# A change to a kernel

A Trainium2 kernel in raw Bass for eight cores. Each change is traced through the code before it is run; then its result is given, and at the end why.

## The inputs

The reference program's inputs, by name, type and shape, before any split over the cores:

~~~text
L0_attn_hidden_states: float32 [4, 2048, 4096]
L0_attn_Wq: float32 [4096, 4096]
L0_attn_Wk: float32 [4096, 1024]
L0_attn_Wv: float32 [4096, 1024]
L0_attn_Wo: float32 [4096, 4096]
L0_ffn_gate_qweight: int32 [4096, 1376]
L0_ffn_gate_scales: float32 [32, 11008]
L0_ffn_gate_qzeros: int32 [32, 1376]
L0_ffn_up_qweight: int32 [4096, 1376]
L0_ffn_up_scales: float32 [32, 11008]
L0_ffn_up_qzeros: int32 [32, 1376]
L0_ffn_down_qweight: int32 [11008, 512]
L0_ffn_down_scales: float32 [86, 4096]
L0_ffn_down_qzeros: int32 [86, 512]
~~~

## The kernel

This version passes the check below. Parts that the changes do not touch are left out, as marked.

~~~python
import numpy as np
from contextlib import ExitStack
import concourse.bass as bass
import concourse.mybir as mybir
from concourse.bass_utils import run_bass_kernel_spmd
F32 = mybir.dt.float32
BF16 = mybir.dt.bfloat16
I32 = mybir.dt.int32
I16 = mybir.dt.int16
ALU = mybir.AluOpType
AF = mybir.ActivationFunctionType
AX = mybir.AxisListType
# ... lines 13 to 17 left out
GN = 16.0
THETA = 10000.0
EPS = 1e-5
NEG = -30000.0
SCALE = float(1.0 / np.sqrt(np.float64(D)))
GROUPS = ([("V", 0, False), ("K", 0, False), ("K", 1, False), ("V", 1, False),
# ... lines 24 to 26 left out
TILES = ([(g, t) for t0 in (0, 4) for g in (0, 1) for t in range(t0, t0 + 4)]
         + [(g, t) for g in range(2, len(GROUPS)) for t in range(8)])
NT = len(TILES)
RING = 13
TILES += [(g, t) for g in range(len(GROUPS), len(GROUPS) + 8) for t in range(8)]
K_LIST = [i for i in range(NT) if GROUPS[TILES[i][0]][0] == "K"]
V_LIST = [i for i in range(NT) if GROUPS[TILES[i][0]][0] == "V"]
Q_LIST = [i for i in range(NT) if GROUPS[TILES[i][0]][0] == "Q"]
E_LIST = [i for i in range(NT) if GROUPS[TILES[i][0]][0] != "V"]
KT_LIST = [i for i in K_LIST if GROUPS[TILES[i][0]][2] or TILES[i][1] == 7]
KN = {i: n for n, i in enumerate(K_LIST)}
VN = {i: n for n, i in enumerate(V_LIST)}
QN = {i: n for n, i in enumerate(Q_LIST)}
EN = {i: n for n, i in enumerate(E_LIST)}
KTN = {i: n for n, i in enumerate(KT_LIST)}
BN = {i: n + 1 for n, i in enumerate(i for i in range(NT) if i not in QN)}
NB = len(BN)
ST_SLOT = {i: 15 + n if n < 8 else i + 1 for n, i in enumerate(V_LIST[:16])}
NG = len(GROUPS) + 8
NLY = 11
GU = ([(f, h) for h in range(2) for f in range(2)]
      + [(f, h) for f in range(2, NF) for h in range(2)])
UO = {fh: u for u, fh in enumerate(GU)}
# ... lines 50 to 63 left out
HP = [(0, 8), (8, 16), (16, 24), (24, 32), (32, 35), (35, 40), (40, 48), (48, 51), (51, 56), (56, 64),
      (64, 72), (72, 80), (80, 86)]
def ring_use(n):
    return n // RING + (1 if n % RING >= 8 else 0)
# ... lines 68 to 73 left out
def build_program():
    nc = bass.Bass("TRN2", target_bir_lowering=False)
    es = ExitStack()
    def din(name, shape, dty):
        return nc.dram_tensor(name, shape, dty, kind="ExternalInput").ap()
    def dint(name, shape, dty):
        return nc.dram_tensor(name, shape, dty, kind="Internal").ap()
    x_pre = din("x_pre", [2, 128, 32, 512], F32)
    x_main = din("x_main", [2, 128, 32, 512], F32)
    x_res = din("x_res", [8, 8, 128, 512], F32)
    wqkv = din("wqkv", [12, 128, 32, 512], F32)
    wo_t = din("wo_t", [8, 128, 32, 512], F32)
    pk_t = din("pk_t", [NF, 128, 2, 33, 16], I32)
    ss_t = din("ss_t", [NF, 128, 2, 128], F32)
# ... lines 88 to 94 stand in the diff
    c_cos = din("c_cos", [128, 9, 64], F32)
    c_sin = din("c_sin", [128, 9, 64], F32)
    out = nc.dram_tensor("out", [M, 4096], F32, kind="ExternalOutput").ap()
    e_sp = dint("e_sp", [2, 2, 8, 512], F32)
    o_sp = dint("o_sp", [7, 2, 128, 4, 512], BF16)
# ... lines 100 to 102 left out
    BASE = 16512
    XT, RG, R2, WW = BASE, BASE + 65536, BASE + 118784, BASE + 184320
    def sb(name, shape, dty, off):
        return nc.alloc_sbuf_tensor_at(name, shape, dty, offset=off)
# ... lines 107 to 120 left out
    ring = [sb(f"ring{i}", [128, 4, 512], BF16, RG + 4096 * i) for i in range(RING)]
    ly = ([sb(f"ly{i}", [128, 512], F32, R2 + 58368 + 2048 * i) for i in range(3)]
          + [sb(f"ly{i}", [128, 512], F32, WW + 23808 + 2048 * (i - 3)) for i in range(3, 5)]
          + [sb(f"ly{i}", [128, 512], F32, RG + 40960 + 2048 * (i - 5)) for i in range(5, NLY)])
# ... lines 125 to 130 left out
    eG = sb("eG", [128, 8, 512], BF16, R2 + 25088)
# ... lines 132 to 143 left out
    ws = [sb(f"ws{i}", [128, 66, 128], BF16, R2 + 16896 * i) for i in range(3)]
    ws.append(sb("ws3", [128, 66, 128], BF16, RG))
    pk = [sb(f"pk{i}", [128, 2, 33, 16], I32, R2 + 50688 + 4224 * i) for i in range(2)]
    wd = [sb(f"wd{i}", [128, 4, 8, 128], BF16, R2 + 35840 + 8192 * i) for i in range(3)]
    wd.append(sb("wd3", [128, 4, 8, 128], BF16, WW + 6912))
# ... lines 149 to 155 stand in the diff
    el = sb("el", [128, 2, 2, 4, 8], F32, WW + 3072)
    stat = sb("stat", [128, 6, 2, 4], F32, WW + 3584)
    skTh = sb("skTh", [128, 8, 64], BF16, WW + 3840)
    vh = sb("vh", [128, 2, 512], BF16, WW + 4864)
    cos = sb("cos", [128, 9, 64], F32, WW + 6912)
    sin = sb("sin", [128, 9, 64], F32, WW + 9216)
    sqr = [sb(f"sqr{i}", [128, 512], BF16, WW + 11520 + 1024 * i) for i in range(2)]
# ... lines 163 to 168 stand in the diff
    junk2 = [sb(f"junk2{i}", [128, 512], BF16, WW + 19712 + 1024 * i) for i in range(4)]
    Y = [sb(f"Y{i}", [128, 512], F32, WW + 15616 + 2048 * i) for i in range(4)]
    ss = [sb(f"ss{i}", [128, 2, 128], F32, WW + 3840 + 1024 * i) for i in range(2)]
    hst = [sb(f"hst{i}", [128, 512], BF16, WW + 6912 + 1024 * i) for i in range(4)]
    SG = [sb(f"SG{i}", [128, 512], F32, WW + 11520 + 2048 * i) for i in range(2)]
    dss = [sb(f"dss{i}", [128, 7, 128], BF16, WW + 19712 + 1792 * i) for i in range(2)]
    X1 = ([sb(f"X1{i}", [128, 512], F32, WW + 15616 + 2048 * i) for i in range(2)]
          + [sb(f"X1{i}", [128, 512], F32, WW + 23808 + 2048 * (i - 2)) for i in range(2, 4)])
    st = sb("st", [128, 2, 8, 8], F32, WW + 27904)
    lnp = [sb(f"lnp{i}", [128, 8, 7], F32, WW + 3072 + 256 * i) for i in range(2)]
    ps = es.enter_context(nc.psum_tensor("ps", [128, 8, 512], F32))
    def bank(i):
        return ps[:, i, :]
# ... lines 182 to 189 stand in the diff
    pe_T, pe_S, pe_PB, pe_VB, pe_O = (sem(n) for n in ("pe_T", "pe_S", "pe_PB", "pe_VB", "pe_O"))
# ... lines 191 to 196 stand in the diff
    dv_dpk, dv_wd, dv_y2, dv_st2, dv_out = (sem(n) for n in ("dv_dpk", "dv_wd", "dv_y2", "dv_st2", "dv_out"))
    ac_step, ac_e, ac_l, ac_enG, ac_G = (sem(n) for n in ("ac_step", "ac_e", "ac_l", "ac_enG", "ac_G"))
    ac_se, ac_qT, ac_PTp, ac_Sb = (sem(n) for n in ("ac_se", "ac_qT", "ac_PTp", "ac_Sb"))
    ac_O, ac_sq, ac_row, ac_te, ac_sg, ac_x1, ac_sq2, ac_out = (
        sem(n) for n in ("ac_O", "ac_sq", "ac_row", "ac_te", "ac_sg", "ac_x1", "ac_sq2", "ac_out"))
    ac_st, ac_st2 = sem("ac_st"), sem("ac_st2")
    d_c, d_cb = sem("d_c"), sem("d_cb")
    d_xp = [sem(f"d_xp{i}") for i in range(8)]
    d_xq = [sem(f"d_xq{i}") for i in range(4)]
    d_xm1 = [sem(f"d_xm1{i}") for i in range(8)]
    d_ring = [sem(f"d_ring{i}") for i in range(RING)]
    d_elst, d_el = sem("d_elst"), [sem(f"d_el{i}") for i in range(4)]
    d_ost = [sem("d_ost0"), sem("d_ost1")]
    d_oT = [sem("d_oT0"), sem("d_oT1")]
    d_xr = [sem("d_xr0"), sem("d_xr1")]
    d_yst = [sem(f"d_yst{i}") for i in range(4)]
# ... lines 213 to 219 stand in the diff
    d_out0, d_out1 = sem("d_out0"), sem("d_out1")
    def hb_at(k0, k1):
        b, at = (0, 0) if k0 < 35 else ((1, 35) if k0 < 51 else (2, 51))
        return hb[b][:, k0 - at:k1 - at, :]
    def kind(i):
        return GROUPS[TILES[i][0]][0] if 0 <= i < NT else None
# ... lines 226 to 229 left out
    def tok(i):
        return TILES[i][1]
    def el_before(i):
        kv = col(i)
        if tok(i) == 0:
            return el[:, 0, kv // 4, kv % 4, 7:8]
# ... lines 236 to 248 stand in the diff
            for j in range(4 * c, 4 * c + 4):
                if i >= NT:
                    x = oT[tt // 4][:, c, tt % 4, (j % 4) * 128:(j % 4 + 1) * 128]
                else:
                    x = (xt if main(i) else xp)[tt // 4][:, j, (tt % 4) * 128:(tt % 4 + 1) * 128]
                mm = t.matmul(bank(b), x, w_[:, j % 4, :], start=(j == 0), stop=(j == 31))
            return mm
        def dense(i):
            g, tt = TILES[i]
# ... lines 258 to 266 stand in the diff
                if tt == 0:
                    n = 8 * g + c
                    t.wait_ge(d_ring[n % RING], 16 * ring_use(n))
                if i == 32:
                    t.wait_ge(d_xp[c], 32)
                elif i == 36:
                    t.wait_ge(d_xm1[c], 32)
                if i in (NT, NT + 4) and c == 0:
                    t.wait_ge(d_oT[tt // 4], 112)
                if NT <= i < NT + 8 and c == 7:
                    t.wait_ge(ac_O, 57 + tt)
                mm = dense_mm(i, c, i % 2)
                if i >= 8 * NG - 4 and c % 2 == 0:
                    row_quarter(4 * (i - 8 * NG + 4) + c // 2)
                if c == 7:
                    mm.then_inc(pe_dense, 1)
                elif tt == 7:
                    mm.then_inc(pe_w, 1)
        def key_transposes(i):
            n = KTN[i]
            src = ko if main(i) else None
            t.wait_ge(d_cb, 64)
# ... lines 289 to 291 left out
            if main(i):
                t.wait_ge(dv_ko, KN[i] + 1)
# ... lines 294 to 296 left out
            for h in range(4):
                mm = t.transpose(TBb[:, 512 + h * 128:512 + (h + 1) * 128],
                                 sqr[i % 2][:, h * 128:(h + 1) * 128], ident[:])
                if src is not None:
                    mm = t.transpose(TBb[:, h * 128:(h + 1) * 128],
                                     src[:, tok(i), h * 128:(h + 1) * 128], ident[:])
            mm.then_inc(pe_KT, 1)
        def state_sum(i):
            n, tt = VN[i], tok(i)
            t.wait_ge(dv_ko, n + 1)
            t.wait_ge(ac_G, 4)
            t.wait_ge(dv_bank, BN[i])
# ... lines 309 to 311 left out
            for h in range(4):
                mm = t.matmul(ps[:, 6, h * 128:(h + 1) * 128], ko_p[:, tt, h * 128:(h + 1) * 128],
                              v_[:, h * 128:(h + 1) * 128], start=True, stop=True)
            mm.then_inc(pe_D, 1)
        def q_transposes(i):
# ... lines 317 to 322 left out
            for h in range(4):
                mm = t.transpose(TBb[:, 512 + h * 128:512 + (h + 1) * 128],
                                 sqr[i % 2][:, h * 128:(h + 1) * 128], ident[:])
            for h in range(4):
                mm = t.transpose(TBb[:, h * 128:(h + 1) * 128],
                                 qtr[i % 2][:, h * 128:(h + 1) * 128], ident[:])
            mm.then_inc(pe_T, 1)
        def scores(i):
            n, tt = QN[i], tok(i)
            if n % 32 == 0:
                t.wait_ge(dv_halo, col(i) // 4 + 1)
                t.wait_ge(ac_G, 16 + 8 * (col(i) // 4 + 1))
# ... lines 335 to 339 left out
            for h in range(4):
                mm = t.matmul(ps[:, 3 + h // 2, (h % 2) * 192:(h % 2 + 1) * 192],
                              sqT[n % 2][:, h * 128:(h + 1) * 128],
                              skT[:, col(i) % 4, tt * 128:tt * 128 + 192], start=True, stop=True)
            mm.then_inc(pe_S, 1)
        def weights_T(i):
# ... lines 346 to 348 left out
            for h in range(4):
                mm = t.matmul(ps[:, 5, h * 128:(h + 1) * 128], Pm[n % 2][:, h, 128:256], ident[:],
                              start=False, stop=True, skip_group_check=True)
            mm.then_inc(pe_PB, 1)
            for h in range(4):
                mm = t.matmul(ps[:, 6, h * 64:(h + 1) * 64], Pm[n % 2][:, h, 0:128], ident[:, 0:64],
                              start=True, stop=True)
            if tt < 7:
                if n // 8 * 7 + tt:
                    t.wait_ge(dv_T, n // 8 * 7 + tt)
                mm = t.matmul(ps[:, 4, 384:512], ko[:, tt, kv * 128:(kv + 1) * 128],
                              vv[:, tt, kv * 128:(kv + 1) * 128], start=True, stop=True)
            mm.then_inc(pe_VB, 1)
# ... lines 362 to 372 left out
        def post(i):
            if kind(i - 4) == "Q":
                outputs(i - 4)
            if kind(i - 3) == "Q":
                weights_T(i - 3)
            if kind(i - 2) == "Q":
# ... lines 379 to 385 left out
            if kind(i - 1) == "K" and i > 12:
                gsum(i - 1)
            if kind(i - 1) == "Q":
                q_transposes(i - 1)
        def row_quarter(n):
# ... lines 391 to 397 left out
            for j in range(8):
                mm = t.transpose(tb[:, j * 128:(j + 1) * 128],
                                 xrow[r % 4][:].rearrange("t a b -> t (a b)")
                                 .rearrange("t (p j) -> t j p", j=32)[:, 8 * q + j, :], ident[:])
            mm.then_inc(pe_x1, 1)
        for c in range(8):
            t.wait_ge(d_xp[c], 16)
            t.wait_ge(d_xm1[c], 16)
            for i in range(8):
                if i == 4:
                    t.wait_ge(d_ring[(8 + c) % RING], 16)
                mm = dense_mm(i, c, i)
                if c == 7:
                    mm.then_inc(pe_dense, 1)
        for c in range(8):
            if c % 2 == 0:
                t.wait_ge(d_xq[c // 2], 16)
            for i in range(8, 12):
                if c == 0:
                    t.wait_ge(dv_bank, BN[i - 8])
                mm = dense_mm(i, c, i - 8)
# ... lines 419 to 431 stand in the diff
            b = 2 * ((u + 1) % 4)
            t.wait_ge(dv_ws, f + 1)
            if u < 3:
                t.wait_ge(dv_te, (8, 15, 16)[u])
                t.wait_ge(ac_te, (8, 15, 16)[u])
            elif u == 3:
                t.wait_ge(dv_bank, NB + 64)
            for mat in range(2):
# ... lines 440 to 444 left out
                for kt in range(32):
                    if u == 0 and kt % 4 == 2:
                        row_quarter(16 + 8 * mat + kt // 4)
                    mm = t.matmul(bank(b + mat), ws[f % 4][:, mat * 33 + kt, :], x1T[half][:, kt, :],
                                  start=(kt == 0), stop=(kt == 31))
                mm.then_inc(pe_gu, 1)
        def down_mm(G, tt, c, kt):
            return t.matmul(bank(down_bank(G, tt)), hb_at(kt, kt + 1)[:, 0, tt * 128:(tt + 1) * 128],
                            wd[(11 * G + c) % 4][:, :, kt - CH[c][0], :], start=(kt == 0), stop=(kt == NF - 1))
        for G in range(16):
            for c, (k0, k1) in enumerate(CH):
                q = 11 * G + c
                if G == 15 and c >= 8:
                    continue
                t.wait_ge(d_wd[q % 4], 16 * (q // 4 + 1))
                for kt in range(k0, k1):
# ... lines 461 to 467 stand in the diff
                        elif kt == 0:
                            t.wait_ge(dv_y2, 4 * (G - 2) + tt + 1)
                        mm = down_mm(G, tt, c, kt)
                        if kt == NF - 1:
                            mm.then_inc(pe_dn, 1)
                        elif kt == k1 - 1 and tt == 3:
                            mm.then_inc(pe_wd, 1)
        for tt in range(4):
            for c in range(8, 11):
# ... lines 477 to 479 left out
                for kt in range(*CH[c]):
                    mm = down_mm(15, tt, c, kt)
            mm.then_inc(pe_dn, 1)
    def dve_program(v):
        step = Count()
        def heads(b):
            return bank(b).rearrange("p (h d) -> p h d", h=4)
        def stat_of(what, i):
            return stat[:, what, i % 2, :]
        def negmax(i):
            v.wait_ge(pe_dense, i + 1)
            return v.tensor_reduce(out=stat_of(0, i), in_=heads(bank_of(i)), axis=AX.X, op=ALU.max, negate=True)
        def rope_products(i):
            Ab, Bb = (A_m, B_m) if main(i) else (A_p, B_p)
            tt = tok(i) if main(i) else 8
            src = heads(bank_of(i))
# ... lines 496 to 502 stand in the diff
                                   op0=ALU.mult, op1=ALU.mult)
            return v.tensor_tensor(out=dst[:, :, 64:128], in0=src[:, :, 0:64], in1=sn, op=ALU.mult)
        def rope_sum(i):
            Ab, Bb = (A_m, B_m) if main(i) else (A_p, B_p)
            return v.tensor_tensor(out=sqr[i % 2][:], in0=Ab[:], in1=Bb[:], op=ALU.add)
        def k_front(i):
            if i not in KTN:
                negmax(i).then_inc(dv_nm, 1)
                return
            negmax(i)
            if KTN[i]:
                v.wait_ge(dv_sk, KTN[i])
            rope_products(i).then_inc(dv_nm, 1)
        def k_gate(i):
            if i in KTN:
                n = KTN[i]
                if n >= 2:
                    v.wait_ge(pe_KT, n - 1)
                v.wait_ge(dv_nm, EN[i] + 1)
                rope_sum(i).then_inc(dv_sk, 1)
# ... lines 523 to 528 stand in the diff
            v.reciprocal(out=stat_of(2, i), in_=stat_of(1, i)).then_inc(dv_step, 1)
            step.next()
            v.wait_ge(ac_enG, n + 1)
            v.wait_ge(dv_step, step.n)
            dst = ko if main(i) else ko_p
            if 8 <= n < 16:
                v.wait_ge(pe_D, n - 7)
            for h in range(4):
                s = slice(h * 128, (h + 1) * 128)
                ins = v.scalar_tensor_tensor(out=dst[:, tok(i), s], in0=ek[i % 2][:, s],
                                             scalar=stat[:, 2, i % 2, h:h + 1], in1=ga[i % 2][:, s],
                                             op0=ALU.mult, op1=ALU.mult)
            ins.then_inc(dv_ko, 1)
        def k_evac(i):
# ... lines 543 to 546 left out
            if main(i):
                v.tensor_copy(out=koT[:, :, tok(i) * 128:(tok(i) + 1) * 128], in_=dec)
                v.tensor_copy(out=skT[:, :, 64 + tok(i) * 128:64 + (tok(i) + 1) * 128],
# ... lines 550 to 558 left out
        def v_evac(i):
            n, tt = VN[i], tok(i)
            v.wait_ge(pe_dense, i + 1)
            if main(i):
                if n == 24:
                    v.wait_ge(pe_O, 32)
                dst = vv[:, tt, :]
            elif tt == 7:
                dst = vh[:, n // 8, :]
            else:
                if n >= 8:
                    v.wait_ge(pe_D, n - 1)
                dst = vr[n if n < 8 else n % 2][:]
            v.tensor_scalar(out=dst, in0=bank(bank_of(i)), scalar1=0.5, scalar2=0.0,
                            op0=ALU.mult, op1=ALU.add).then_inc(dv_bank, 1)
        def pre_state(i):
# ... lines 575 to 581 left out
            for h in range(4):
                ins = v.scalar_tensor_tensor(out=Ts[:, kc * 4 + h, :], in0=Ts[:, kc * 4 + h, :],
# ... lines 584 to 586 left out
            ins.then_inc(dv_Tp, 1)
        def s_mask(i):
# ... lines 589 to 593 left out
            for b in range(2):
                ins = v.scalar_tensor_tensor(
                    out=sws[:, 2 * b:2 * b + 2, :].rearrange("p h c -> p (h c)"),
                    in0=ps[:, 3 + b, 0:384], scalar=SCALE, in1=mk[:], op0=ALU.mult, op1=ALU.add)
            ins.then_inc(dv_step, 1)
# ... lines 599 to 603 left out
        def s_norm(i):
# ... lines 605 to 608 left out
            for h in range(4):
                ins = v.tensor_scalar(out=Pm[n % 2][:, h, 64:256], in0=Pm[n % 2][:, h, 64:256],
                                      scalar1=stat[:, 5, i % 2, h:h + 1], scalar2=0.0,
                                      op0=ALU.mult, op1=ALU.add)
            ins.then_inc(dv_P, 1)
# ... lines 614 to 621 left out
        def q_sum(i):
            n = QN[i]
            if n >= 2:
                v.wait_ge(pe_T, n - 1)
            v.wait_ge(dv_nm, EN[i] + 1)
            rope_sum(i).then_inc(dv_sq, 1)
        def q_norm(i):
            n = QN[i]
            kv = col(i) % 4
            v.wait_ge(ac_e, EN[i] + 1)
            v.reciprocal(out=stat_of(2, i), in_=stat_of(1, i)).then_inc(dv_step, 1)
            v.wait_ge(dv_step, step.next())
            v.wait_ge(ac_G, 16 + 8 * (col(i) // 4 + 1))
            for h in range(4):
                s = slice(h * 128, (h + 1) * 128)
                ins = v.scalar_tensor_tensor(out=qtr[i % 2][:, s], in0=ek[i % 2][:, s],
                                             scalar=stat[:, 2, i % 2, h:h + 1],
                                             in1=eG[:, tok(i), kv * 128:(kv + 1) * 128],
                                             op0=ALU.mult, op1=ALU.mult)
            ins.then_inc(dv_q, 1)
        def state(i):
# ... lines 643 to 646 left out
            if tok(i):
                v.wait_ge(dv_T, n // 8 * 7 + tok(i))
# ... lines 649 to 652 left out
        def q_slot(i):
            at = None
            if kind(i - 2) == "Q":
                at = s_mask(i - 2)
            if kind(i) == "Q":
# ... lines 658 to 660 left out
            if kind(i) == "Q":
                if QN[i]:
                    v.wait_ge(dv_sq, QN[i])
                rope_products(i).then_inc(dv_nm, 1)
            if kind(i - 3) == "Q":
# ... lines 666 to 668 left out
            if kind(i) == "Q":
                q_sum(i)
                q_norm(i)
            if kind(i - 3) == "Q" and tok(i - 3) < 7:
                state(i - 3)
        v_evac(0)
        v_evac(1)
        v_evac(2)
# ... lines 677 to 691 stand in the diff
        for i in range(12, NT):
            if kind(i) == "V":
                v_evac(i)
            if kind(i) == "K":
                k_front(i)
            q_slot(i)
            if kind(i - 1) == "K" and i > 12:
# ... lines 699 to 704 stand in the diff
                if ST_SLOT[k] == i:
                    pre_state(k)
            if i == 34:
                v.wait_ge(d_cb, 64)
                halo(0)
                for b in range(2):
                    ins = v.memset(Pm[b][:, :, 0:64], 0.0)
            if i == 84:
                halo(1)
        def dq(f, p):
            b, z = f % 4, f % 2
            w16 = ws[b][:].bitcast(I16)
            if p < 4:
# ... lines 718 to 725 left out
                ins = v.tensor_scalar(out=w16[:, :, p * 32:(p + 1) * 32],
# ... lines 727 to 729 left out
                if p == 3:
                    ins.then_inc(dv_pk, 1)
            elif p < 6:
                m = p - 4
                v.wait_ge(dv_pk, f + 1)
                v.tensor_tensor(out=w16[:, m * 33:m * 33 + 32, :], in0=w16[:, m * 33:m * 33 + 32, :],
                                in1=w16[:, m * 33 + 32, :].unsqueeze(1).broadcast_to([128, 32, 128]),
                                op=ALU.subtract).then_inc(dv_step, 1)
                step.next()
            else:
# ... lines 740 to 743 left out
                ins = v.tensor_tensor(out=ws[b][:, j0:j0 + 16, :], in0=w16[:, j0:j0 + 16, :],
                                      in1=ss[z][:, m, :].unsqueeze(1).broadcast_to([128, 16, 128]),
                                      op=ALU.mult)
                if p == 9:
                    ins.then_inc(dv_ws, 1)
# ... lines 749 to 758 left out
        def row_pieces(r):
# ... lines 760 to 762 left out
            for g in (0, 2, 4, 5, 6):
                n = 7 * r + g
                v.wait_ge(d_ly[n % NLY], 16 * (n // NLY + 1))
                ins = v.tensor_scalar(out=xrow[r % 4][:, 4 * g:4 * g + 4, :].rearrange("p a b -> p (a b)"),
                                      in0=ly[n % NLY][:], scalar1=lnp[0][:, r, 2:3],
                                      scalar2=lnp[0][:, r, 4:5], op0=ALU.add, op1=ALU.mult)
            ins.then_inc(dv_row, 1)
# ... lines 770 to 775 left out
        for b in range(2):
            ins = v.memset(lnp[b][:, :, 6:7], EPS)
        ins.then_inc(dv_eps, 1)
        for w in range(64):
            i = NT + w
            if w < 4:
                q_slot(i)
            v.wait_ge(pe_dense, i + 1)
            v.wait_ge(d_xr[w % 2], 16 * (w // 2 + 1))
            if w >= 4:
                v.wait_ge(d_yst[w % 4], 16 * (w // 4))
# ... lines 787 to 793 stand in the diff
                v.wait_ge(ac_O, 64)
                v.wait_ge(d_ost[0], 16 * 28)
                v.wait_ge(d_ost[1], 16 * 28)
            if 8 <= w < 28:
# ... lines 798 to 805 left out
        def h_mult(u):
# ... lines 807 to 810 left out
            v.tensor_tensor(out=hst[u % 4][:], in0=bank(2 * ((u + 1) % 4) + 1), in1=SG[u % 2][:],
                            op=ALU.mult).then_inc(dv_h, 1)
        def dq_down(k):
# ... lines 814 to 821 left out
            for p in range(4):
                ins = v.tensor_scalar(out=w16[:, :, p * 32:(p + 1) * 32], in0=dpk[b][:].bitcast(I16),
                                      scalar1=4 * p, scalar2=15,
                                      op0=ALU.logical_shift_right, op1=ALU.bitwise_and)
            ins.then_inc(dv_dpk, 1)
            v.wait_ge(dv_dpk, k + 1)
            for s, (k0, k1) in enumerate(SEG):
                ins = v.tensor_tensor(out=w16[:, k0:k1, :], in0=w16[:, k0:k1, :],
                                      in1=w16[:, 86 + s, :].unsqueeze(1).broadcast_to([128, k1 - k0, 128]),
                                      op=ALU.subtract)
            ins.then_inc(dv_step, 1)
            v.wait_ge(dv_step, step.next())
            v.wait_ge(d_dss[b], 16 * (k // 2 + 1))
            for s, (k0, k1) in enumerate(SEG):
                ins = v.tensor_tensor(out=wst[:, k0:k1, :], in0=w16[:, k0:k1, :],
                                      in1=dss[b][:, s, :].unsqueeze(1).broadcast_to([128, k1 - k0, 128]),
                                      op=ALU.mult)
            ins.then_inc(dv_wd, 1)
# ... lines 840 to 861 left out
        for z in range(64):
            G, tt = z // 4, z % 4
# ... lines 864 to 867 left out
            v.tensor_tensor(out=yrow[tt][:, 512 * (G % 8):512 * (G % 8) + 512], in0=bank(down_bank(G, tt)),
                            in1=X1[tt][:], op=ALU.add).then_inc(dv_y2, 1)
            if G == 15:
                row_var(1, 4 + tt, dv_st2, ac_sq2)
                out_rows(4 + tt)
            elif z == 31:
                for r in range(4):
                    row_var(1, r, dv_st2, ac_sq2)
# ... lines 876 to 892 stand in the diff
            a.wait_ge(ac_step, step.next())
# ... lines 894 to 911 stand in the diff
            if n < 56:
                if n >= 2:
                    a.wait_ge(d_ost[n % 2], 16 * (n // 2))
                dst = ost[n % 2][:]
            else:
                if tt >= 4:
                    a.wait_ge(pe_dense, NT)
                dst = oT[tt // 4][:, 7, tt % 4, :]
            a.activation(out=dst, in_=bank(7), func=AF.Copy).then_inc(ac_O, 1)
        def q_evac(i):
            n = QN[i]
            a.wait_ge(pe_T, n + 1)
            if n >= 2:
                a.wait_ge(pe_S, n - 1)
            a.activation(out=sqT[n % 2][:], in_=TBb[:, 512:1024], func=AF.Copy)
            if n >= 3:
                a.wait_ge(pe_O, n - 2)
            a.activation(out=qT[n % 3][:], in_=TBb[:, 0:512], func=AF.Copy).then_inc(ac_qT, 1)
        def s_exps(i):
# ... lines 931 to 934 left out
            for h in range(4):
                ins = a.activation(out=Pm[n % 2][:, h, 64:256], in_=sws[:, h, :], func=AF.Exp,
                                   bias=stat[:, 3, i % 2, h:h + 1], scale=1.0,
                                   accum_out=stat[:, 4, i % 2, h:h + 1])
            ins.then_inc(ac_se, 1)
        def prev_evac(i):
# ... lines 941 to 944 left out
            a.activation(out=PTp[n % 2][:], in_=ps[:, 6, 0:256].rearrange("p (h q) -> p h q", h=4),
                         func=AF.Copy).then_inc(ac_PTp, 1)
        def state_bf(i):
# ... lines 948 to 953 left out
            if tok(i):
                a.wait_ge(dv_T, n // 8 * 7 + tok(i))
            a.activation(out=Sb[n % 2][:], in_=Ts[:, kv, :], func=AF.Identity,
                         scale=el_before(i)).then_inc(ac_Sb, 1)
        def q_slot(i):
            if kind(i - 4) == "Q":
                o_evac(i - 4)
            if kind(i - 1) == "Q":
                q_evac(i - 1)
            if kind(i - 2) == "Q":
                s_exps(i - 2)
            if kind(i) == "Q":
                exps(i)
            if kind(i - 3) == "Q":
# ... lines 968 to 986 stand in the diff
                a.wait_ge(done, k - 1)
            a.activation(out=junk[k % 2][:], in_=src, func=AF.Identity, scale=1.0 / HID,
                         accum_out=st[:, 0, r, g:g + 1])
            a.activation(out=junk[2 + k % 2][:], in_=src, func=AF.Square, scale=1.0 / 64,
                         accum_out=st[:, 1, r, g:g + 1]).then_inc(done, 1)
        def row_std(p, r, var, done):
            z = lnp[p]
            a.wait_ge(var, r + 1)
            a.activation(out=z[:, r, 4:5], in_=z[:, r, 3:4], func=AF.Ln, bias=z[:, r, 6:7],
                         scale=1.0).then_inc(ac_step, 1)
            a.wait_ge(ac_step, step.next())
            a.activation(out=z[:, r, 4:5], in_=z[:, r, 4:5], func=AF.Exp, scale=-0.5).then_inc(ac_step, 1)
            a.wait_ge(ac_step, step.next())
            a.activation(out=z[:, r, 5:6], in_=z[:, r, 2:3], func=AF.Identity,
                         scale=z[:, r, 4:5]).then_inc(done, 1)
        def row_pieces(r):
# ... lines 1003 to 1005 left out
            for g in (1, 3, 7):
                n = 7 * r + g
                if g < 7:
                    a.wait_ge(d_ly[n % NLY], 16 * (n // NLY + 1))
                ins = a.activation(out=xrow[r % 4][:, 4 * g:4 * g + 4, :].rearrange("p a b -> p (a b)"),
                                   in_=Y[r % 4][:] if g == 7 else ly[n % NLY][:], func=AF.Identity,
                                   scale=lnp[0][:, r, 4:5], bias=lnp[0][:, r, 5:6])
            ins.then_inc(ac_row, 1)
        def row_evac(r):
            for q in (1, 3):
                a.wait_ge(pe_x1, 4 * r + q + 1)
                a.activation(out=x1T[r // 4][:, 8 * q:8 * q + 8, r % 4 * 128:(r % 4 + 1) * 128],
                             in_=ps[:, 4 + q, :].bitcast(BF16).rearrange("p (j t) -> p j t", j=8),
                             func=AF.Copy).then_inc(ac_te, 1)
        for w in range(64):
            if w < 4:
                q_slot(NT + w)
            a.wait_ge(dv_bank, NB + w + 1)
            sums(Y[w % 4][:], junk, w, w % 8, w // 8, ac_sq)
# ... lines 1025 to 1033 left out
        for u in range(len(GU)):
# ... lines 1035 to 1037 left out
            a.activation(out=SG[u % 2][:], in_=bank(2 * ((u + 1) % 4)), func=AF.Silu).then_inc(ac_sg, 1)
        def residual(z):
            G, tt = z // 4, z % 4
            r = 4 * (G // 8) + tt
            a.wait_ge(d_x1[tt], 16 * (G + 1))
            a.activation(out=X1[tt][:], in_=X1[tt][:], func=AF.Identity,
                         scale=lnp[0][:, r, 4:5], bias=lnp[0][:, r, 5:6]).then_inc(ac_x1, 1)
        def out_rows(r):
            row_std(1, r, dv_st2, ac_st2)
            a.wait_ge(ac_st2, r + 1)
            for j in range(2, 4):
                y_ = yrow[r % 4][:, 1024 * j:1024 * j + 1024]
                a.activation(out=y_, in_=y_, func=AF.Identity, scale=lnp[1][:, r, 4:5],
# ... lines 1051 to 1053 left out
        for z in range(64):
            G, tt = z // 4, z % 4
            a.wait_ge(dv_y2, z + 1)
            sums(yrow[tt][:, 512 * (G % 8):512 * (G % 8) + 512], junk2, z, 4 * (G // 8) + tt, G % 8, ac_sq2)
            if G < 15:
                residual(z + 4)
            if G == 15:
                out_rows(4 + tt)
            elif z == 31:
                for r in range(4):
                    out_rows(r)
    def pool_program(g):
        def w_chunk(n):
            c = n % 8
            if n >= 8 + RING:
                g.wait_ge(pe_w if (n - RING) % 8 < 7 else pe_dense, w_freed(n - RING))
            g.dma_start(out=ring[n % RING][:] if n >= 8 else first_w[c][:],
                        in_=(wqkv[SLAB_OF[n // 8]] if n < NT else wo_t[n // 8 - 16])[:, 4 * c:4 * c + 4, :]
                        ).then_inc(d_ring[n % RING] if n >= 8 else d_xm1[c], 16)
        def w_freed(n):
            return (n // 8 - 1) * 7 + n % 8 + 1 if n % 8 < 7 else n // 8 * 8 + 8
        def m_chunk(half, c):
            g.dma_start(out=xt[half][:, 4 * c:4 * c + 4, :],
                        in_=x_main[half][:, 4 * c:4 * c + 4, :]).then_inc(d_xm1[c] if half else d_xp[c], 16)
        for c in range(8):
            g.dma_start(out=xp[0][:, 4 * c:4 * c + 4, :],
# ... lines 1080 to 1090 stand in the diff
                g.wait_ge(pe_dense, 12)
                for c in range(4):
                    m_chunk(0, c)
            elif n == 25:
                for c in range(4, 8):
                    m_chunk(0, c)
            elif n == 34:
# ... lines 1098 to 1100 left out
            elif n == 44:
                g.wait_ge(dv_Tp, 16)
                g.wait_ge(ac_G, 16)
# ... lines 1104 to 1117 left out
        for z in range(64):
            G, tt = z // 4, z % 4
            if G:
                g.wait_ge(dv_y2, z - 3)
            g.dma_start(out=X1[tt][:], in_=y_sp[4 * (G // 8) + tt][:, 512 * (G % 8):512 * (G % 8) + 512]
# ... lines 1123 to 1129 left out
                            g.wait_ge(ac_out, 2 * r + j - 1)
                        g.dma_start(out=out[128 * r:128 * r + 128, 1024 * j:1024 * j + 1024],
                                    in_=yrow[r][:, 1024 * j:1024 * j + 1024]).then_inc(d_out0, 16)
    def sp_program(y):
        def xr_load(w):
# ... lines 1135 to 1141 stand in the diff
                k = i - 1
                n = KN[k]
                row = el_m if main(k) else el_p
                y.wait_ge(ac_G, n + 1)
                y.dma_start(out=e_sp[n // 16][n // 8 % 2][tok(k):tok(k) + 1, :],
# ... lines 1147 to 1150 left out
                with nc.allow_non_contiguous_dma(reason="a column of decays for each head"):
                    y.dma_start(out=el[:, n // 16, n // 8 % 2, :, tok(k):tok(k) + 1],
                                in_=e_sp[n // 16][n // 8 % 2][tok(k):tok(k) + 1, :]
                                .rearrange("t (h d) -> d h t", h=4)).then_inc(d_el[n // 8], 16)
            if kind(i - 4) == "Q":
# ... lines 1156 to 1160 left out
            if i in (124, 128):
# ... lines 1162 to 1166 left out
                y.wait_ge(pe_dense, i)
# ... lines 1168 to 1178 left out
        def ly_load(n):
            r, g = n // 7, n % 7
            if n >= NLY:
                m = n - NLY
# ... lines 1183 to 1185 left out
            y.dma_start(out=ly[n % NLY][:], in_=y_sp[r][:, 512 * g:512 * g + 512]).then_inc(d_ly[n % NLY], 16)
        for w in range(64):
            y.wait_ge(dv_bank, NB + w + 1)
            y.dma_start(out=y_sp[w % 8][:, 512 * (w // 8):512 * (w // 8) + 512],
                        in_=Y[w % 4][:]).then_inc(d_yst[w % 4], 16)
# ... lines 1191 to 1201 left out
            elif w == 55:
                y.wait_ge(pe_dense, 8 * NG - 8)
# ... lines 1204 to 1221 left out
        def hb_load(half, n):
            k0, k1 = HP[n]
            y.dma_start(out=hb_at(k0, k1), in_=h_sp[half][:, k0:k1, :]).then_inc(d_hb[n], 16)
# ... lines 1225 to 1306 left out
def _weights(inputs):
# ... lines 1308 to 1312 left out
    wqkv = np.stack([c.reshape(32, 128, 512).transpose(1, 0, 2) for c in cols])
    p = np.arange(128)
    j = np.arange(32)
    il = 128 * (p[None, :] // 4) + 8 * (j[:, None] // 2) + 2 * (p[None, :] % 4) + j[:, None] % 2
    n = np.arange(128)
# ... lines 1318 to 1320 left out
    feat = (np.arange(32)[:, None] * 128 + hid[None, :]).reshape(-1)
    wo_t = np.ascontiguousarray(wo[:, feat].reshape(32, 128, 8, 512).transpose(2, 1, 0, 3))
    words = np.array([[word_of(w, kt) for w in range(16)] for kt in range(NF)])
    ffn = 8 * words[:, e // 2] + in_tile[None, :]
    pk_t = np.empty((NF, 128, 2, 33, 16), np.int32)
    ss_t = np.empty((NF, 128, 2, 128), np.float32)
    for m, nm in enumerate(("gate", "up")):
# ... lines 1328 to 1337 left out
    dpk_t = np.empty((32, 128, 93, 16), np.int32)
    dss_t = np.empty((32, 128, 7, 128), np.float32)
    dqr = dq[ffn.T.reshape(-1)].reshape(128, NF, 32, 16)
    dpk_t[:, :, 0:NF, :] = dqr.transpose(2, 0, 1, 3)
    for s, (k0, _) in enumerate(SEG):
# ... lines 1343 to 1345 left out
    ident = np.eye(128, dtype=np.float32)
    tri = np.triu(np.ones((128, 128), np.float32))
    qi = np.arange(128)[:, None]
    pos = np.arange(192)[None, :] - 64
    ok = (pos <= qi) & (pos >= qi - 64)
    mN = np.where(ok, 0.0, NEG).astype(np.float32)
    mF = np.where(ok & (pos >= 0), 0.0, NEG).astype(np.float32)
# ... lines 1353 to 1359 stand in the diff
def kernel(**inputs):
    if "nc" not in _NC:
        _NC["nc"] = build_program()
    x = np.asarray(inputs["L0_attn_hidden_states"])
    shared, feat, first, trig = _weights(inputs)
    maps = []
    for core in range(8):
        b, hf = core // 2, core % 2
        xm = x[b, hf * M:(hf + 1) * M]
        xp = x[b, 0:M] if hf else np.zeros((M, HID), np.float32)
        def halves(a):
            return np.ascontiguousarray(a.reshape(2, 512, 32, 128).transpose(0, 3, 2, 1))
        def table(t):
            rows = t[hf * M:(hf + 1) * M].reshape(8, 128, 64)
            rows = np.concatenate([rows, t[None, M - 128:M]], axis=0)
            return np.ascontiguousarray(rows.transpose(1, 0, 2))
        d = dict(shared)
        d.update(x_main=halves(xm), x_pre=halves(xp),
                 x_res=np.ascontiguousarray(xm[:, feat].reshape(8, 128, 8, 512).transpose(2, 0, 1, 3)),
                 c_maskF=shared["c_maskN"] if hf else first,
                 c_cos=table(trig[0]), c_sin=table(trig[1]))
        maps.append(d)
    res = run_bass_kernel_spmd(_NC["nc"], maps, core_ids=list(range(8)))
    out = np.empty((B, N, HID), np.float32)
    for core in range(8):
# ... lines 1385 to 1387 left out
~~~

## The check

Each version is built for the chip and then run in the instruction-level simulator with its race detector on. The run must end, and the outputs must be finite and agree with the reference within bounds. A version can fail by a data race, a semaphore race, a deadlock, NaN or inf, wrong values, a read of memory that it has not written, or a refusal by the build. The simulator fills memory that was never written with NaN and refuses most reads of bytes that still belong to an earlier tile.

## Change 1, to the kernel above

~~~diff
--- before.py
+++ after.py
@@ -88,7 +88,6 @@
     dpk_t = din("dpk_t", [32, 128, 93, 16], I32)
     dss_t = din("dss_t", [32, 128, 7, 128], F32)
     c_ident = din("c_ident", [128, 128], F32)
-    c_U = din("c_U", [128, 128], F32)
     c_cmask = din("c_cmask", [128, 128], F32)
     c_maskN = din("c_maskN", [128, 384], F32)
     c_maskF = din("c_maskF", [128, 384], F32)
@@ -149,7 +148,6 @@
     wst = sb("wst", [128, 93, 128], BF16, RG + 17408)
     dpk = [sb("dpk0", [128, 93, 16], I32, R2 + 59136), sb("dpk1", [128, 93, 16], I32, RG + 41216)]
     ident = sb("ident", [128, 128], BF16, WW)
-    Uc = sb("Uc", [128, 128], F32, WW + 256)
     cmask = sb("cmask", [128, 128], BF16, WW + 768)
     maskN = sb("maskN", [128, 384], BF16, WW + 1024)
     maskF = sb("maskF", [128, 384], BF16, WW + 1792)
@@ -163,6 +161,8 @@
     qtr = [sb(f"qtr{i}", [128, 512], BF16, WW + 13568 + 1024 * i) for i in range(2)]
     ek = [sb(f"ek{i}", [128, 512], F32, WW + 15616 + 2048 * i) for i in range(2)]
     ga = [sb(f"ga{i}", [128, 512], F32, WW + 19712 + 2048 * i) for i in range(2)]
+    g_hi, g_mid = qtr
+    g_lo = [sb(f"g_lo{i}", [128, 512], BF16, WW + 19712 + 2048 * i) for i in range(2)]
     Ts = sb("Ts", [128, 8, 128], F32, WW + 23808)
     xr = [sb(f"xr{i}", [128, 512], F32, WW + 6912 + 2048 * i) for i in range(2)]
     junk = [sb(f"junk{i}", [128, 512], BF16, WW + 11520 + 1024 * i) for i in range(4)]
@@ -182,8 +182,12 @@
     TBb = ps[:, 2, :].bitcast(BF16)
     def down_bank(G, tt):
         return (4 * (G % 2) + 2 + tt) % 8
+    def in_block(i):
+        return NT + 8 <= i < 8 * NG - 8
     def bank_of(i):
-        return i if i < 8 else (i - 8 if i < 12 else i % 2)
+        if i < 12:
+            return i % 8
+        return 4 * (i // 4 % 2) + i % 4 if in_block(i) else i % 2
     def sem(name):
         return es.enter_context(nc.semaphore(name))
     pe_dense, pe_w, pe_G, pe_KT, pe_D = (sem(n) for n in ("pe_dense", "pe_w", "pe_G", "pe_KT", "pe_D"))
@@ -191,6 +195,7 @@
     pe_x1, pe_gu, pe_dn, pe_wd = (sem(n) for n in ("pe_x1", "pe_gu", "pe_dn", "pe_wd"))
     dv_step, dv_bank, dv_nm, dv_ko, dv_sk = (sem(n) for n in ("dv_step", "dv_bank", "dv_nm", "dv_ko", "dv_sk"))
     dv_skT, dv_halo, dv_Tp, dv_T, dv_snm = (sem(n) for n in ("dv_skT", "dv_halo", "dv_Tp", "dv_T", "dv_snm"))
+    ac_hi, ac_mid, dv_rest, dv_lo = (sem(n) for n in ("ac_hi", "ac_mid", "dv_rest", "dv_lo"))
     dv_sq, dv_q, dv_PT, dv_P = (sem(n) for n in ("dv_sq", "dv_q", "dv_PT", "dv_P"))
     dv_eps, dv_st, dv_row, dv_te = sem("dv_eps"), sem("dv_st"), sem("dv_row"), sem("dv_te")
     dv_pk, dv_ws, dv_h = (sem(n) for n in ("dv_pk", "dv_ws", "dv_h"))
@@ -213,7 +218,8 @@
     d_ly = [sem(f"d_ly{i}") for i in range(NLY)]
     d_pk, d_ss = [sem("d_pk0"), sem("d_pk1")], [sem("d_ss0"), sem("d_ss1")]
     d_hst = [sem(f"d_hst{i}") for i in range(4)]
-    d_hb = [sem(f"d_hb{i}") for i in range(len(HP))]
+    d_hb = d_ly + [sem(f"d_hb{i}") for i in range(NLY, len(HP))]
+    HB0 = [16 * len(range(n, 56, NLY)) if n < NLY else 0 for n in range(len(HP))]
     d_dpk, d_dss = [sem("d_dpk0"), sem("d_dpk1")], [sem("d_dss0"), sem("d_dss1")]
     d_x1 = [sem(f"d_x1{i}") for i in range(4)]
     d_wst, d_wd = sem("d_wst"), [sem(f"d_wd{i}") for i in range(4)]
@@ -236,13 +242,17 @@
         return el[:, 1, kv // 4, kv % 4, tok(i) - 1:tok(i)]
     def pe_program(t):
         def gsum(i):
-            t.wait_ge(dv_bank, BN[i])
+            t.wait_ge(dv_lo, KN[i] + 1)
+            if i == K_LIST[0]:
+                t.wait_ge(d_cb, 64)
             if i >= 8:
                 t.wait_ge(ac_G, KN[i])
                 nq = sum(1 for q in Q_LIST if q < i)
                 if nq:
                     t.wait_ge(dv_snm, nq)
-            t.matmul(bank(i if i < 8 else 3), Uc[:], ga[i % 2][:], start=True, stop=True).then_inc(pe_G, 1)
+            for n, part in enumerate((g_hi, g_mid, g_lo[i % 2])):
+                mm = t.matmul(bank(i if i < 8 else 3), cmask[:], part[:], start=(n == 0), stop=(n == 2))
+            mm.then_inc(pe_G, 1)
         def dense_mm(i, c, b):
             g, tt = TILES[i]
             w_ = ring[(8 * g + c) % RING] if g else first_w[c]
@@ -258,9 +268,12 @@
             if i < 14:
                 t.wait_ge(dv_bank, BN[i - 4])
             elif i >= NT + 2:
-                t.wait_ge(dv_bank, NB + i - NT - 1)
+                t.wait_ge(dv_bank, NB + i - NT - (1 if i >= 8 * NG - 6 or i < NT + 8 else 7))
             elif kind(i - 2) == "Q":
                 t.wait_ge(ac_e, EN[i - 2] + 1)
+            elif kind(i - 2) == "K":
+                t.wait_ge(ac_e, EN[i - 2] + 1)
+                t.wait_ge(dv_bank, BN[i - 2])
             else:
                 t.wait_ge(dv_bank, BN[i - 2])
             for c in range(8):
@@ -419,13 +432,31 @@
                 if c == 7:
                     mm.then_inc(pe_dense, 1)
             if c % 2 == 1:
-                t.wait_ge(d_c, 48)
-                gsum(4 + c // 2)
+                    gsum(4 + c // 2)
         for i in range(12, NT):
             dense(i)
             post(i)
+        def wo_block(i0):
+            for i in range(i0, i0 + 4):
+                if i >= NT + 16:
+                    t.wait_ge(dv_bank, NB + i - NT - 7)
+                elif i % 4 < 2 and i < NT + 12:
+                    t.wait_ge(dv_bank, NB + 7 + i % 4)
+            for c in range(8):
+                if i0 % 8 == 0:
+                    n = i0 + c
+                    t.wait_ge(d_ring[n % RING], 16 * ring_use(n))
+                for i in range(i0, i0 + 4):
+                    mm = dense_mm(i, c, bank_of(i))
+                    if c == 7:
+                        mm.then_inc(pe_dense, 1)
+                    elif i % 8 == 7:
+                        mm.then_inc(pe_w, 1)
         for i in range(NT, 8 * NG):
-            dense(i)
+            if not in_block(i):
+                dense(i)
+            elif i % 4 == 0:
+                wo_block(i)
             if i < NT + 4:
                 post(i)
         for u, (f, half) in enumerate(GU):
@@ -461,7 +492,7 @@
                     if G % 8 == 0:
                         for n, piece in enumerate(HP):
                             if piece[0] == kt:
-                                t.wait_ge(d_hb[n], 16 * (G // 8 + 1))
+                                t.wait_ge(d_hb[n], HB0[n] + 16 * (G // 8 + 1))
                     for tt in range(4):
                         if kt == 0 and G < 2:
                             t.wait_ge(dv_h, 169 + 2 * G + tt // 2)
@@ -496,7 +527,7 @@
             cs = cos[:, tt, :].unsqueeze(1).broadcast_to([128, 8, 64])
             sn = sin[:, tt, :].unsqueeze(1).broadcast_to([128, 4, 64])
             dst = Bb[:].rearrange("p (h d) -> p h d", h=4)
-            v.wait_ge(d_c, 48)
+            v.wait_ge(d_c, 32)
             v.tensor_tensor(out=Ab[:].rearrange("p (e d) -> p e d", e=8),
                             in0=bank(bank_of(i)).rearrange("p (e d) -> p e d", e=8), in1=cs, op=ALU.mult)
             v.scalar_tensor_tensor(out=dst[:, :, 0:64], in0=src[:, :, 64:128], scalar=-1.0, in1=sn,
@@ -523,6 +554,13 @@
             v.wait_ge(ac_l, KN[i] + 1)
             v.scalar_tensor_tensor(out=ga[i % 2][:], in0=bank(bank_of(i)), scalar=0.0, in1=ga[i % 2][:],
                                    op0=ALU.min, op1=ALU.subtract).then_inc(dv_bank, 1)
+        def k_rest(i):
+            v.wait_ge(ac_hi, KN[i] + 1)
+            v.tensor_tensor(out=ga[i % 2][:], in0=ga[i % 2][:], in1=g_hi[:], op=ALU.subtract).then_inc(dv_rest, 1)
+        def k_lo(i):
+            v.wait_ge(ac_mid, KN[i] + 1)
+            v.wait_ge(dv_rest, KN[i] + 1)
+            v.tensor_tensor(out=g_lo[i % 2][:], in0=ga[i % 2][:], in1=g_mid[:], op=ALU.subtract).then_inc(dv_lo, 1)
         def k_norm(i):
             n = KN[i]
             v.wait_ge(ac_e, EN[i] + 1)
@@ -677,15 +715,14 @@
         k_front(4)
         v_evac(3)
         k_gate(4)
-        k_front(5)
-        k_gate(5)
-        k_norm(4)
-        k_front(6)
-        k_gate(6)
-        k_norm(5)
-        k_front(7)
-        k_gate(7)
-        k_norm(6)
+        k_rest(4)
+        for i in range(5, 8):
+            k_front(i)
+            k_lo(i - 1)
+            k_gate(i)
+            k_rest(i)
+            k_norm(i - 1)
+        k_lo(7)
         for i in range(8, 12):
             v_evac(i)
         k_norm(7)
@@ -699,6 +736,8 @@
                 k_norm(i - 1)
             if kind(i) == "K":
                 k_gate(i)
+                k_rest(i)
+                k_lo(i)
             if i - 2 in KTN:
                 k_evac(i - 2)
             for k in V_LIST[:16]:
@@ -787,7 +826,7 @@
                 v.wait_ge(ac_sq, w - 3)
             if w >= 60:
                 v.wait_ge(ac_row, w - 59)
-            v.tensor_tensor(out=Y[w % 4][:], in0=bank(i % 2), in1=xr[w % 2][:],
+            v.tensor_tensor(out=Y[w % 4][:], in0=bank(bank_of(i)), in1=xr[w % 2][:],
                             op=ALU.add).then_inc(dv_bank, 1)
             if w == 5:
                 v.wait_ge(pe_O, 64)
@@ -876,17 +915,18 @@
                     out_rows(r)
     def act_program(a):
         step = Count()
-        def exps(i):
+        def exps(i, h0=0, h1=4):
             a.wait_ge(dv_nm, EN[i] + 1)
-            for h in range(4):
+            for h in range(h0, h1):
                 s = slice(h * 128, (h + 1) * 128)
                 ins = a.activation(out=ek[i % 2][:, s], in_=ps[:, bank_of(i), s], func=AF.Exp,
                                    bias=stat[:, 0, i % 2, h:h + 1], scale=1.0,
                                    accum_out=stat[:, 1, i % 2, h:h + 1])
-            ins.then_inc(ac_e, 1)
-        def k_front(i):
-            exps(i)
+            if h1 == 4:
+                ins.then_inc(ac_e, 1)
+        def k_log(i):
             g = ga[i % 2]
+            a.wait_ge(dv_nm, EN[i] + 1)
             if KN[i] >= 2:
                 a.wait_ge(dv_ko, KN[i] - 1)
             a.activation(out=g[:], in_=bank(bank_of(i)), func=AF.Abs).then_inc(ac_step, 1)
@@ -894,18 +934,28 @@
             a.activation(out=g[:], in_=g[:], func=AF.Exp, scale=-1.0).then_inc(ac_step, 1)
             a.wait_ge(ac_step, step.next())
             a.activation(out=g[:], in_=g[:], func=AF.Ln, bias=1.0).then_inc(ac_l, 1)
+        def k_hi(i):
+            a.wait_ge(dv_bank, BN[i])
+            if KN[i]:
+                a.wait_ge(pe_G, KN[i])
+            if KN[i] == 24:
+                a.wait_ge(pe_T, 32)
+            a.activation(out=g_hi[:], in_=ga[i % 2][:], func=AF.Copy).then_inc(ac_hi, 1)
+        def k_mid(i):
+            a.wait_ge(dv_rest, KN[i] + 1)
+            a.activation(out=g_mid[:], in_=ga[i % 2][:], func=AF.Copy).then_inc(ac_mid, 1)
         def k_decay(i):
             n = KN[i]
             G = bank(i if i < 8 else 3)
             a.wait_ge(pe_G, n + 1)
-            a.activation(out=ga[i % 2][:], in_=G, func=AF.Exp, scale=-1.0).then_inc(ac_enG, 1)
+            a.activation(out=ga[i % 2][:], in_=G, func=AF.Exp, scale=-1.0 / GN).then_inc(ac_enG, 1)
             if main(i):
-                a.activation(out=eG[:, tok(i), :], in_=G, func=AF.Exp)
+                a.activation(out=eG[:, tok(i), :], in_=G, func=AF.Exp, scale=1.0 / GN)
             row = el_m if main(i) else el_p
             if n:
                 a.wait_ge(d_elst, 16 * n)
             a.activation(out=row[96:128, :], in_=ps[96:128, i if i < 8 else 3, :],
-                         func=AF.Exp).then_inc(ac_G, 1)
+                         func=AF.Exp, scale=1.0 / GN).then_inc(ac_G, 1)
         def o_evac(i):
             n, tt = QN[i], tok(i)
             a.wait_ge(pe_O, n + 1)
@@ -968,19 +1018,24 @@
                 prev_evac(i - 3)
             if kind(i - 2) == "Q":
                 state_bf(i - 2)
-        k_front(4)
-        k_front(5)
-        k_decay(4)
-        k_front(6)
-        k_decay(5)
-        k_front(7)
-        k_decay(6)
+        for i in range(4, 8):
+            k_log(i)
+            k_hi(i)
+            exps(i, 0, 2)
+            if i > 4:
+                k_decay(i - 1)
+            k_mid(i)
+            exps(i, 2, 4)
         k_decay(7)
         for i in range(12, NT):
             if kind(i - 1) == "K" and i > 12:
                 k_decay(i - 1)
             if kind(i) == "K":
-                k_front(i)
+                k_log(i)
+                k_hi(i)
+                exps(i, 0, 2)
+                k_mid(i)
+                exps(i, 2, 4)
             q_slot(i)
         def sums(src, junk, k, r, g, done):
             if k >= 2:
@@ -1080,11 +1135,12 @@
                         in_=x_pre[0][:, 4 * c:4 * c + 4, :]).then_inc(d_xp[c], 16)
             w_chunk(c)
             w_chunk(8 + c)
+            if c == 1:
+                for dst, src in ((ident, c_ident), (cmask, c_cmask), (maskN, c_maskN), (maskF, c_maskF)):
+                    g.dma_start(out=dst[:], in_=src).then_inc(d_cb, 16)
         for c in range(4):
             g.dma_start(out=xp[1][:, 8 * c:8 * c + 8, :],
                         in_=x_pre[1][:, 8 * c:8 * c + 8, :]).then_inc(d_xq[c], 16)
-        for dst, src in ((ident, c_ident), (cmask, c_cmask), (maskN, c_maskN), (maskF, c_maskF)):
-            g.dma_start(out=dst[:], in_=src).then_inc(d_cb, 16)
         for n in range(16, 8 * NG):
             w_chunk(n)
             if n == 20:
@@ -1135,7 +1191,7 @@
             if w >= 2:
                 y.wait_ge(dv_bank, NB + w - 1)
             y.dma_start(out=xr[w % 2][:], in_=x_res[w // 8][w % 8]).then_inc(d_xr[w % 2], 16)
-        for dst, src in ((Uc, c_U), (cos, c_cos), (sin, c_sin)):
+        for dst, src in ((cos, c_cos), (sin, c_sin)):
             y.dma_start(out=dst[:], in_=src).then_inc(d_c, 16)
         for i in range(NT + 4):
             if kind(i - 1) == "K":
@@ -1353,7 +1409,7 @@
     inv = 1.0 / THETA ** (2.0 * np.arange(64, dtype=np.float64) / D)
     fr = np.arange(N, dtype=np.float64)[:, None] * inv[None, :]
     shared = dict(wqkv=wqkv, wo_t=wo_t, pk_t=pk_t, ss_t=ss_t, dpk_t=dpk_t, dss_t=dss_t,
-                  c_ident=ident, c_U=(tri / GN).astype(np.float32), c_cmask=tri,
+                  c_ident=ident, c_cmask=tri,
                   c_maskN=np.tile(mN, (1, 2)))
     trig = [np.cos(fr).astype(np.float32), np.sin(fr).astype(np.float32)]
     return shared, feat, np.tile(mF, (1, 2)), trig
~~~

### Trace

1. Hunks in order.
 - `c_U`/`Uc` are removed; `cmask` becomes the stationary operand of `gsum`.
 - `g_hi, g_mid = qtr` and `g_lo[i]` are new names: the first 1024 bytes of `ga[i]`.
 - `in_block`/`bank_of`: `wo` tiles use eight banks in blocks of four.
 - New semaphores `ac_hi, ac_mid, dv_rest, dv_lo`; `d_hb` shares `d_ly` with base `HB0`.
 - `gsum` becomes three bf16 matmuls behind `dv_lo`; `dense` waits change; the prelude drops its `d_c` wait; `wo_block` is added.
 - `d_c` 48 becomes 32; DVE gains `k_rest`/`k_lo`; Y reads `bank_of(i)`.
 - ACT: `k_front` splits into `k_log`, `k_hi`, `exps(0,2)`, `k_mid`, `exps(2,4)`; `k_decay` scales by 1/GN.
 - Constant DMAs move to c == 1; `c_U` leaves the input map.

2. Operands of the new `gsum`. `cmask[:]` and the three parts are bf16 [128,128] by [128,512], with fp32 output in one 2 KiB bank. `start=(n == 0)` clears the bits and the other two add. `cmask` is cast from F32 by `g.dma_start`, which the Trainium skill allows on the GpSimd queue. First use waits `t.wait_ge(d_cb, 64)`, the sum of four 16s. Dividing by GN moves into the Exp scales of `k_decay`: exp(-G/16), exp(G/16), the same values. Removing `Uc` leaves two `d_c` DMAs, 32. These close.

3. `g_lo` over `ga`. `k_lo` reads fp32 element k at byte 4k and writes bf16 at byte 2k. The write never runs ahead of the read in ascending order, and an fp32 two-input op has no 2-port mode. `k_lo` waits `ac_mid`, so `k_mid`'s read of `ga` is complete. `k_decay` writes `ga` after `pe_G`, hence after `g_lo` is consumed. Closed.

4. `g_hi`/`g_mid` reuse. `k_hi` waits `pe_G >= KN[i]`, so the preceding `gsum` has read both. `k_mid` follows on ACT. `q_norm` writes `qtr` only after `ac_G` of 24 or 32, which lies behind those `gsum`s. For KN 24, `pe_T >= 32` covers the Q readers. Closed for data.

5. First trips in the prelude.
 - ACT, i=4: `k_log(4)`, `k_hi(4)` on `dv_bank` 5, `exps(4,0,2)`, `k_mid(4)` on `dv_rest` 1, then `exps(4,2,4)`.
 - DVE: `k_gate(4)` needs `ac_l` 1, then `k_rest(4)`, `k_front(5)`, `k_lo(4)` on `ac_mid` 1. No cycle here.
 - At i=5, `k_hi(5)` needs `pe_G` 1, from `gsum(4)` at c=1, needing `dv_lo` 1: available.

6. Which bank does `gsum(4)` write, and who still reads it? The target is `bank(i if i < 8 else 3)`, bank 4. `bank_of(4)` is also 4, so the K projection being read by `exps` is in that bank. Readers: `exps(4,2,4)` takes `in_=ps[:, bank_of(i), s]` for heads 2 and 3, columns 256 to 511, and is issued after `k_mid(4)`.
 `gsum(4)` waits only `dv_lo` 1 and `d_cb` 64. `dv_lo` 1 comes from `k_lo(4)`, behind `ac_mid` 1, which is `k_mid(4)`'s increment. That proves ACT finished `k_mid(4)` and says nothing of the two activations after it.

7. Does another wait bring `ac_e` 1 to PE first? Before c=1, PE passes `d_xp`, `d_xm1`, `d_ring`, `d_xq` and `dv_bank` for tiles 0 to 3. DVE's `ac_e` wait is in `k_norm(4)`, which follows `k_lo(4)`. The `i >= 8` branch is skipped. The old `gsum` waited `dv_bank`, behind `ac_l`, behind all four `exps`, in a strict FIFO; that chain is gone. The added `ac_e` wait sits in `dense`, used from tile 12 on. So the PE write of bank 4 and the ACT read of bank 4 are unordered. The Trainium skill's PSUM page makes TensorE write against ScalarE read in one bank and quadrant a collision, and overwriting the source also spoils heads 2 and 3. The same holds for tiles 5, 6 and 7.

8. Later K tiles: `gsum` uses bank 3 while `exps` reads `bank_of(i)`, i%2, and `dense(i+2)` waits `ac_e`. No such race there.

9. K after Q. `k_hi(i)` waits `dv_bank BN[i]`, from `k_gate(i)`, which DVE runs after `q_slot(i)`. Does that slot need ACT's later `q_slot(i)`?
 `GROUPS` is partly left out. With V n=24 directly after the 32nd Q at L, `v_evac` would wait `pe_O` 32 from post(L+4), while `dense(L+3)` waits that `v_evac`; so K must follow Q there.
 The call of `s_norm` is left out too, but PE runs `weights_T(i-3)` before the scores of i-2, and DVE's slot begins with `s_mask(i-2)`. Hence `s_norm(i-3)` must precede slot i, so slot i runs `s_norm(i-2)`, which needs `s_exps(i-2)`. ACT issues that in `q_slot(i)`, after `k_hi(i)`.
 The ring: `k_hi` waits for `k_gate`, behind `s_norm`, which waits for `s_exps`, behind `k_hi`. By this inference a deadlock stands at the first K after Q, far later in the run.

10. `wo_block`, tiles 136 to 183. Tile 136 is in bank 0; its old contents, tile 134, are released by the `dv_bank` waits: `NB + 7` covers w=6. Tile 137 in bank 1 waits `NB + 8`, w=7. Later blocks wait `NB + i - NT - 7`, tile i-8 of the same bank. Banks 2 to 7 on the first blocks rest on the attention tail; `dense(135)` and `ac_O` waits lie before them, with some lines left out. After the block, `dense(184)` waits `NB + 55`, tile 182, while bank 0 was last used by tile 176. Closed as far as printed.

11. `HB0` for n=0: six loads of 0, 11, …, 55 give 96, and `d_hb` waits 112, then 128. Whether every `ly` load precedes is in lines left out.

12. Weighing. Two faults stand: the unordered bank 4 access at the very first K tile (steps 6 and 7, all printed), and a later ring that needs inference about left-out calls. The first is met earlier on every schedule as an absent ordering, and the race detector runs with the simulation. The forecast is a data race between `gsum(4)` and `exps(4,2,4)`, with the hang behind it.

Verdict before the run: it fails with a data race (chance of passing: 4 in 100).

### Result

The version failed with a data race.

~~~text
PsumBankConflict: PSUM bank conflict (core 0): PE WRITE(ps) and the earlier Activation READ(ps) both use PSUM bank 4, partitions 0-31, and nothing orders them: the earlier instruction is Activation instruction #9 and engine PE is only synchronized with Activation instructions through #7.
Prior Instruction I-33948 : ACT Activation out=[dt.float32@ek0_156_set+384:[[512, 128], [1, 128]], dt.float32@stat_147_set+11:[[48, 128], [1, 1]]] in=[dt.float32@ps_set+2432:[[4096, 128], [1, 128]], dt.float32@stat_147_set+3:[[48, 128], [1, 1]], 1, 0] func=ActivationFunctionType.Exp  update:S[ac_e]++1
Current Instruction I-516 :  PE Matmult out=[dt.float32@ps_set+2048:[[4096, 128], [1, 512]]] in=[dt.bfloat16@qtr0_154_set:[[512, 128], [1, 512]], dt.bfloat16@cmask_143_set:[[128, 128], [1, 128]]] start_tensor_calc=True stop_tensor_calc=False tile_size=(128, 128) tile_position=(0, 0) 
~~~

## Trying a fix

Steps 6 and 7 found it: PE `I-516` is `gsum(4)`'s first matmul; ACT instruction #9 reads bank 4 at `ps_set+2432`, head 3, while PE knows #7, `k_mid(4)`. `gsum` needs `ac_e`. Step 9's likely ring is cured alongside: `q_slot` moves before `k_hi`.

~~~diff
--- before.py
+++ after.py
@@ -244,4 +244,5 @@
         def gsum(i):
             t.wait_ge(dv_lo, KN[i] + 1)
+            t.wait_ge(ac_e, EN[i] + 1)
             if i == K_LIST[0]:
                 t.wait_ge(d_cb, 64)
@@ -1033,9 +1034,11 @@
             if kind(i) == "K":
                 k_log(i)
+                q_slot(i)
                 k_hi(i)
                 exps(i, 0, 2)
                 k_mid(i)
                 exps(i, 2, 4)
-            q_slot(i)
+            else:
+                q_slot(i)
         def sums(src, junk, k, r, g, done):
             if k >= 2:
~~~

`ac_e` at `EN[i] + 1` follows all four exps, and none of them waits for its own `gsum`, so tiles 4 to 7 close without a ring. With `k_log` still first, DVE gets `ac_l`, and `s_exps(i - 2)` no longer stands behind `k_hi(i)`. The moved slot needs PE's `post(i)` and DVE's slot, both ahead of `k_gate(i)`. The left-out waits, the shared `d_ly` counts and the block banks remain the risk; a pass is more likely. Chance of passing: 77 in 100.

The patched version passed the check.

The run confirms the version in the simulator; it was not run on a chip. The patch cures the bank 4 race but adds more order than needed: from tile 12 on `gsum(i)` writes bank 3 and still waits for `exps(i, 2, 4)`, giving up that overlap. By the printed lines an `if i < 8:` guard would keep it. The `q_slot` hunk rests on a guess at left-out lines, and no run tested it alone.

## Why change 1 failed

A TensorE write to a PSUM bank must be ordered, directly or through a chain of waits, after another engine's earlier reads of that bank in the quadrants that it writes; a count raised by an earlier instruction of the reading engine does not cover later ones.

Before the change all four exps preceded the log chain on ACT, and `dv_bank` came behind `ac_l`, so PE was ordered after them.

The rule is on the Trainium skill's PSUM page. By that page an overlap on one bank and quadrant is an error on the chip, where colliding reads mostly get wrong data, so the kernel can fail on a chip too.

The trace in hindsight. The forecast of the race was right, and steps 6 and 7 decided it.

One detail of step 10 is false. For tile 184, `i >= 8 * NG - 6` and `i < NT + 8` are both untrue, so `dense(184)` subtracts 7 and waits `NB + 49`, not `NB + 55`. That is tile 176, the last user of bank 0, so the step's conclusion there stands.

Step 9 rested on left-out `GROUPS` lines and the unseen call of `s_norm`. Its ring was never seen in a run, since the race came first. The patched version issues `q_slot(i)` before `k_hi(i)`, which removes the ring as described; that it passes does not show whether the ring stood in change 1.

Step 10 (attention tail) and step 11 (`ly` loads) also rested on left-out lines. The patched version leaves both places as they were, and it passes in the simulator.

To carry over. When activations on one engine are reordered around an increment that another engine's PSUM write relies on, check that every read of that bank still precedes the increment, or order the writer after the last read.
